# A change to a kernel

A Trainium2 kernel in raw Bass. Each change is traced through the code before it is run; then its result is given, and at the end why.

## The inputs

From the reference program:

~~~python
kernel_name = 'mk_adaln_attn_ffn_d1_seqx_r8_0d0b8c'
~~~

The reference program's inputs, by name, type and shape:

~~~text
x: float32 [64, 32, 512]
itok_B_0_15: int32 [64]
condB_codebook: float32 [64]
L0_cond_weights: float32 [16, 32, 32]
L0_attn_Wq: float32 [512, 4096]
L0_attn_bq: float32 [4096]
L0_attn_Wk: float32 [512, 4096]
L0_attn_bk: float32 [4096]
L0_attn_Wv: float32 [512, 4096]
L0_attn_bv: float32 [4096]
L0_attn_Wo: float32 [4096, 512]
L0_attn_bo: float32 [512]
L0_attn_gq: float32 [4096]
L0_attn_gk: float32 [4096]
L0_cond2_weight: float32 [512, 512]
L0_cond2_scale_log: float32 [512, 4, 1]
L0_cond2_lora_A: float32 [64, 512]
L0_cond2_lora_B: float32 [512, 64]
L0_ffn_A: float32 [8, 16, 512]
L0_ffn_B: float32 [8, 512, 16]
L0_ffn_Wr: float32 [8, 512]
L0_ffn_br: float32 [8]
~~~

## The kernel

This version passes the check below. Parts that the changes do not touch are left out, as marked.

~~~python
from contextlib import ExitStack
import concourse.bass as bass
from concourse import mybir
F32 = mybir.dt.float32
F32R = mybir.dt.float32r
I32 = mybir.dt.int32
ALU = mybir.AluOpType
ACT = mybir.ActivationFunctionType
AX = mybir.AxisListType.X
P = 128
B, C, D = 64, 32, 512
KI = D // P
TOK = B * C
HALF = TOK // 2
NT = TOK // P
NB = P // C
NCH = 4
TC = NT // NCH
CH = TC * P
H = 32
DH = 128
INNER = H * DH
S16 = 16
NP = H // 2
EPS = 1e-6
SCORE_SCALE = 1.0 / DH ** 0.5
G = 4
RANK = 64
LORA_SCALE = 32.0 / RANK
NCODE = 64
E_ = 8
R_ = 16
LR = E_ * R_ + E_
OUT_SCALE = E_ * (32.0 / R_)
BIG = 3.0e38
MAGIC = 12582912.0
LOG2E = 1.4426950408889634
LN2_HI, LN2_LO = 0.693359375, -2.12194440e-4
TAYLOR = [1 / 5040, 1 / 720, 1 / 120, 1 / 24, 1 / 6, 1 / 2, 1.0]
N_QK = 2 * H
N_V = 32
N_ST = N_QK + N_V
QUADS = 8
STEPS = NCH * NP
NG = STEPS // 4
WA = {1: 0, 2: 256, 6: 1024, 5: 1280, 7: 2048, 3: 2560}
WA_LO = {1: 512, 2: 512, 6: 512, 5: 512, 7: 256, 3: 256, 4: 256}
WV = {1: 0, 2: 3072, 5: 1536, 6: 2560, 7: 4096, 4: 5120, 3: 6144}
WV_LO = {1: 512, 2: 1024, 5: 2048, 6: 3584, 7: 4608, 4: 5632, 3: 6656}
def wa_cols(j, h):
    return (3072 + 512 * (h % 2)) if j == 4 else WA[j]
def levels_qk(s):
    return 0 if s < 5 or s > 61 else 2 if s in (8, 17, 26, 35, 44, 53) else 1
def levels_v(s):
    u = s - N_QK
    if u < 4 or u >= 28:
        return {3: 1, 28: 0}.get(u, 0)
    if u >= 24:
        return (4, 3, 3, 2)[u - 24]
    return (3, 2, 3, 2)[u % 4]
def build(nc, x_nat, x_tr, cond_w, cond_idx, codebook, wqk, wv_in, wo_in, vecs, bo, w2, scale_log,
          lora_a, lora_bt, awr, bmat, br, out_t):
    spill = nc.dram_tensor("score_spill", (H, P, NT * C), F32, kind="Internal").ap()
    v_spill = nc.dram_tensor("v_spill", (NP, NT, P, 2 * DH), F32, kind="Internal").ap()
    with ExitStack() as ctx:
        def sb(name, shape, dt=F32):
            return ctx.enter_context(nc.sbuf_tensor(name, shape, dt))
        def sem(name):
            return ctx.enter_context(nc.semaphore(name))
        vec = sb("vec", [P, H, 5])
# ... lines 71 to 100 left out
        with ExitStack() as mem_a:
            xs_hi = mem_a.enter_context(nc.sbuf_tensor("xs_hi", [P, 7, 2, HALF], F32R))
            xs_lo = mem_a.enter_context(nc.sbuf_tensor("xs_lo", [P, 7, 2, HALF], F32R))
            with ExitStack() as mem_qk:
                wa = mem_qk.enter_context(nc.sbuf_tensor("wa", [P, 4096], F32R))
                qk = mem_qk.enter_context(nc.sbuf_tensor("qk", [P, 4096], F32))
            with ExitStack() as mem_v:
                wv = mem_v.enter_context(nc.sbuf_tensor("wv", [P, 7168], F32R))
                vo = mem_v.enter_context(nc.sbuf_tensor("vo", [P, 2, 512], F32))
        with ExitStack() as mem_b:
            wo_main = mem_b.enter_context(nc.sbuf_tensor("wo_main", [P, 14, 2, 1024], F32R))
            wo_tail = mem_b.enter_context(nc.sbuf_tensor("wo_tail", [P, 2, 2, 1024], F32R))
            ot = mem_b.enter_context(nc.sbuf_tensor("ot", [P, 2, 2, 2, CH], F32R))
# ... lines 114 to 129 left out
        update = (qreg[:, 1024:2048], accr[:, 2048:3072])
# ... lines 131 to 140 left out
        pt = qreg[:, 0:2048].rearrange("p (a h t n) -> p a h t n", a=2, h=2, t=TC)
# ... lines 142 to 155 left out
        low_t = qreg[:, 3136:3648]
        def wo_slot(p):
            return wo_main[:, p] if p < 14 else wo_tail[:, p - 14]
        bank = [ctx.enter_context(nc.psum_tensor(f"bank{i}", [P, 512], F32)) for i in range(8)]
        def bank_a(s):
            return bank[4 - 4 * (s % 2)]
        def bank_b(s):
            return bank[5 - 4 * (s % 2)]
        def bank_c(s):
            return bank[6 - 4 * (s % 2)]
        def values(b):
            return vb_first if b == 1 else vb[b % 2]
        def pv_bank(b, h):
            return bank[4 + (2 * b + h) % 3]
        def mix_bank(g, r):
            return bank[4 * (g == 1) + r]
        def mix_block(q, j):
            src = bank[0][q * C:(q + 1) * C, :].rearrange("p (m t j) -> p j t m", m=C // NB, j=NB)[:, j]
            return mixw[j * C:(j + 1) * C, :, j * C + q:(j + 1) * C:NB], src
        ld_cond = sem("ld_cond")
        ld_x = [sem(f"ld_x{c}") for c in range(NCH)]
        ld_vec = sem("ld_vec")
        ld_code = sem("ld_code")
        ld_quant = [sem("ld_quant0"), sem("ld_quant1")]
        ld_awr = sem("ld_awr")
        ld_ffn = sem("ld_ffn")
# ... lines 182 to 184 left out
        ld_v = [sem("ld_v0"), sem("ld_v1")]
# ... lines 186 to 205 left out
        c11_done = sem("c11_done")
# ... lines 207 to 238 left out
        pt_ready = sem("pt_ready")
        pv_done = sem("pv_done")
        o_hi = sem("o_hi")
        o_lo = sem("o_lo")
# ... lines 243 to 259 left out
        def sq_q_lo(s):
            return 4 * s + 1
        def sq_k_hi(s):
            return 4 * s + 2
        def sq_k_lo(s):
            return 4 * s + 3
        def sq_q_hi(s):
            return 4 * s + 4
        SQ_DIRECT = 8
        N_SQ = 4 * N_QK
        def sq_slot(count):
            return sqst[:, (count - 1 - SQ_DIRECT) % 3, :]
        def acc_of(kind, n):
            return acc[:, kind, n * CH:(n + 1) * CH]
        def quad(s):
            return (s - N_QK) // 4
        block = ctx.enter_context(nc.Block())
        @block.sync
        def _(sp):
            def load_x(c):
                sp.dma_start(x_in[c], x_nat[:, c * TC:(c + 1) * TC, :]).then_inc(ld_x[c], 16)
            sp.dma_start(cw, cond_w).then_inc(ld_cond, 16)
            load_x(0)
# ... lines 283 to 288 left out
            def load_raw(h):
                sp.wait_ge(w_lo[1], h)
                sp.wait_ge(w_lo[4], h)
                sp.wait_ge(s_added[3], h)
                sp.wait_ge(s_added[4], h)
                sp.dma_start(wraw[:, 0:1024], wqk[h]).then_inc(ld_raw, 16)
# ... lines 295 to 333 left out
            def store_v(s, c, done):
                u = s - N_QK
                pair, t0 = 2 * (u // 4) + (c // 10 - 1), 8 * (c % 10 - 1) + 2 * (u % 4)
                sp.wait_ge(done, s + 1)
                sp.dma_start(v_spill[pair, t0:t0 + 2].rearrange("t p n -> p t n"),
                             v_out[c].rearrange("p (t n) -> p t n", t=2)).then_inc(v_stored[c], 16)
            def load_scores(q):
                c, g = q // 4, q % 4
                if q >= 2:
                    sp.wait_ge(pt_ready, 4 * (q - 1))
                sp.dma_start(sc[q % 2].rearrange("p (a n) -> p a n", a=8),
                             spill[8 * g:8 * g + 8, :, c * TC * C:(c + 1) * TC * C].rearrange("a p n -> p a n"))\
                  .then_inc(ld_sc[q % 2], 16)
            def load_v(b):
                if b >= 2:
                    sp.wait_ge(pv_done, 2 * b - 2)
                c, p = b // NP, b % NP
                sp.dma_start(values(b), v_spill[p, c * TC:(c + 1) * TC].rearrange("t p n -> p t n"))\
                  .then_inc(ld_v[b % 2], 16)
            def load_wo(p):
                if p >= 2:
                    sp.wait_ge(wo_lo, p - 1)
                sp.dma_start(wo_raw[p % 2], wo_in[p]).then_inc(ld_wo[p % 2], 16)
            for s in range(N_QK, N_ST):
                u = s - N_QK
                if s == N_ST - 5:
                    for j in (1, 2):
                        sp.wait_ge(v_lo[j], QUADS)
# ... lines 362 to 389 left out
                if u % 4 == 0 and u // 4 + 1 < QUADS:
                    load_v_raw(u // 4 + 1, 0)
                    load_v_raw(u // 4 + 1, 1)
            sp.wait_ge(a1_kept, N_ST)
            sp.wait_ge(c11_done, N_ST)
            sp.wait_ge(c22_done, N_ST)
            sp.wait_ge(c12_done, N_ST)
            sp.dma_start(awr_sb, awr).then_inc(ld_awr, 16)
            def load_res(c):
                if c == 0:
                    sp.wait_ge(wo_lo, NP)
                elif c == 1:
                    sp.wait_ge(low_raw, 2)
                else:
                    sp.wait_ge(stored, 16 * KI * (c - 1))
                sp.dma_start(xr[c % 2], x_tr[:, :, c * CH:(c + 1) * CH]).then_inc(ld_res[c % 2], 16)
            def store_out(c, i):
                sp.wait_ge(fin_done, c * KI + i + 1)
                sp.dma_start(out_t[:, i, c * CH:(c + 1) * CH], xr[c % 2][:, i, :]).then_inc(stored, 16)
# ... lines 409 to 433 left out
        def _(pe):
            def warm_up(count):
                for _ in range(count):
                    pe.matmul(bank[7][:, 0:P], rqk[:, 0:P], rqk[:, 0:P], start=True, stop=True)
# ... lines 438 to 441 left out
            for m in range(C // NB):
                ins = pe.matmul(bank[0][:, m * B:(m + 1) * B], cw[:, m * P:(m + 1) * P], onehot, start=True, stop=True)
            ins.then_inc(mix_raw, 1)
            warm_up(13)
            def mix(g):
                n, kt = g // 2, g % 2
                for r, (c, i) in enumerate(((n, kt), (n + 2, kt), (n + 2, kt + 2), (n, kt + 2))):
                    pe.wait_ge(ld_x[c], 16)
                    if g >= 2:
                        pe.wait_ge(x_act, 4 if g == 2 else 12)
                        pe.wait_ge(x_dve, 7 if g == 2 else 21)
                    for t in range(TC):
                        ins = pe.matmul(mix_bank(g, r)[:, t * P:(t + 1) * P], x_in[c][:, t, i * P:(i + 1) * P],
                                        mixw[:, c * TC + t, :], start=True, stop=True)
                    ins.then_inc(mixed, 1)
            def lora(ob):
                pe.matmul(bank[7 if ob % 2 else 3][:, :], lbt[ob // 2][:, ob * P:(ob + 1) * P], la[ob // 2],
                          start=True, stop=True).then_inc(lora_done, 1)
            def product(s, j, dst, first):
                k = 0
# ... lines 462 to 469 left out
                else:
                    for tp in range(2):
                        t = 2 * ((s - N_QK) % 4) + tp
                        for kt in range(2):
                            for xpart, lo in ((xs_hi, 0), (xs_hi, 1), (xs_lo, 0)):
# ... lines 475 to 478 left out
                                k += 1
                ins.then_inc(p_done[j], 1)
            def weights(s, j):
                if s < N_QK:
                    if s % 2 == 0 and j != 2 and j != 5:
                        pe.wait_ge(w_lo[j], s // 2 + 1)
                elif s % 4 == 0:
                    pe.wait_ge(v_lo[j], quad(s) + 1)
            def p1(s):
                weights(s, 1)
                if s < 2:
                    pe.wait_ge(x_act, 8 * s + 5)
                    pe.wait_ge(x_dve, 14 * s + 9)
                elif s <= N_QK + 1:
                    pe.wait_ge(sq_ready, sq_k_lo(s - 2))
                else:
                    pe.wait_ge(c21_done, s - 1)
                product(s, 1, bank_a(s), True)
            def p2(s):
                weights(s, 2)
                if s < 2:
                    pe.wait_ge(x_act, 8 * s + 8)
                    pe.wait_ge(x_dve, 14 * s + 13)
                if s >= 2:
                    pe.wait_ge(c11_done, s - 1)
                product(s, 2, bank_c(s), True)
            def p6(s):
                weights(s, 6)
                if s < 2:
                    pe.wait_ge(t_lo, 8 * s + 7)
                pe.wait_ge(a1_kept, s + 1)
                product(s, 6, bank_a(s), False)
            def p5(s):
                weights(s, 5)
                if s < 2:
                    pe.wait_ge(w_lo[6], 1)
                    pe.wait_ge(t_lo, 8 * s + 5)
                if s >= 2:
                    pe.wait_ge(c12_done, s - 1)
                product(s, 5, bank_b(s), True)
            def p7(s):
                weights(s, 7)
                if s < 2:
                    pe.wait_ge(t_lo, 8 * s + 6)
                pe.wait_ge(a2_kept, s + 1)
                product(s, 7, bank_a(s), False)
            def p4(s):
                weights(s, 4)
                if s < 2:
                    pe.wait_ge(t_lo, 8 * s + 8)
                pe.wait_ge(a3_kept, s + 1)
                product(s, 4, bank_a(s), False)
            def p3(s):
                weights(s, 3)
                pe.wait_ge(c22_done, s + 1)
                product(s, 3, bank_b(s), False)
            def scores_lo(s):
                pe.wait_ge(gq_lo, s + 1)
                pe.wait_ge(c21_done, s + 1)
                if s == 3:
                    pe.wait_ge(lora_used, 1)
                elif s >= 1:
                    pe.wait_ge(kept_lo, s)
                for t in range(TC):
                    ins = pe.matmul(bank[3][:, t * P:(t + 1) * P], blk["q_lo", s % 2][:, t * P:(t + 1) * P],
                                    blk["k_lo", s % 2][:, t * P:(t + 1) * P], start=True, stop=True)
                ins.then_inc(s_lo, 1)
            def scores_hi(s):
                pe.wait_ge(gq_hi, s + 1)
                pe.wait_ge(c22_done, s + 1)
                if s == 3:
                    pe.wait_ge(lora_used, 2)
                elif s >= 1:
                    pe.wait_ge(kept_hi, s)
                for t in range(TC):
                    ins = pe.matmul(bank[7][:, t * P:(t + 1) * P], blk["q_hi", s % 2][:, t * P:(t + 1) * P],
                                    blk["k_hi", s % 2][:, t * P:(t + 1) * P], start=True, stop=True)
                ins.then_inc(s_hi, 1)
            def norm_sums():
                pe.wait_ge(acc_done, N_SQ - SQ_DIRECT)
                pe.wait_ge(kept_lo, N_QK)
                for t in range(NT):
                    pe.matmul(bank[3][:, t:t + 1], acc[:, 0, t * P:(t + 1) * P], ones[:, 0:1], start=True, stop=True)
                pe.wait_ge(kept_hi, N_QK)
                for j in range(NB):
                    keys = acc[:, 1, :].rearrange("p (t n) -> p t n", t=NT)[:, :, j * C:(j + 1) * C]
                    ins = pe.matmul(bank[7][j * C:(j + 1) * C, :].rearrange("p (t k) -> p t k", t=NT), ones[:, 0:C], keys,
                                    start=True, stop=True)
                ins.then_inc(stat_done, 1)
            pe.wait_ge(mix_done, NB * NB)
            mix(0)
# ... lines 570 to 584 left out
                    lora(1)
                p7(s)
                p1(s + 1)
                p2(s + 1)
                if s == 3:
                    pe.wait_ge(ld_quant[0], 48)
                    pe.wait_ge(kept_lo, 3)
                    lora(0)
                p4(s)
                if s >= 1:
                    scores_hi(s - 1)
                p3(s)
            def pv(b, h):
                q = 2 * b + h
                if h == 0:
                    pe.wait_ge(ld_v[b % 2], 16 * (b // 2 + 1))
                    pe.wait_ge(pt_ready, b + 1)
                if q >= 3:
                    pe.wait_ge(o_lo, q - 2)
                elif q == 0:
                    pe.wait_ge(c21_done, N_ST - 1)
                elif q == 1:
                    pe.wait_ge(c12_done, N_ST - 1)
                else:
                    pe.wait_ge(c11_done, N_ST - 1)
                for t in range(TC):
                    ins = pe.matmul(pv_bank(b, h)[:, t * P:(t + 1) * P], values(b)[:, t, h * DH:(h + 1) * DH],
                                    pt[:, b % 2, h, t, :], start=True, stop=True)
                ins.then_inc(pv_done, 1)
            scores_lo(N_QK - 1)
            p5(N_QK)
            scores_hi(N_QK - 1)
            p6(N_QK)
            for s in range(N_QK, N_ST):
                if s > N_QK:
                    p6(s)
                    p5(s)
                if s + 1 < N_ST:
                    p1(s + 1)
                else:
                    pv(0, 0)
                if s == N_QK:
                    norm_sums()
                if s == N_QK + 2:
                    pe.wait_ge(ld_quant[1], 48)
                    pe.wait_ge(var_ready, 2)
                    lora(2)
                    lora(3)
                p7(s)
                if s + 1 < N_ST:
                    p2(s + 1)
                else:
                    pv(0, 1)
                p4(s)
                p3(s)
            def project_out(b):
                c, p = b // NP, b % NP
                if c == 0:
                    pe.wait_ge(wo_lo, p + 1)
                pe.wait_ge(o_lo, 2 * b + 2)
                for i in range(KI):
                    if b == 0:
                        pe.wait_ge((c21_done, c12_done, c11_done, lora_used)[i], 4 if i == 3 else N_ST)
                    elif p == 0:
                        pe.wait_ge(res_done, KI * (c - 1) + i + 1)
                    k = 0
                    for h in range(2):
                        col = h * D + i * P
                        for wpart, opart in ((0, 0), (0, 1), (1, 0)):
                            ins = pe.matmul(bank[i][:, :], wo_slot(p)[:, wpart, col:col + P], ot[:, b % 2, opart, h, :],
                                            start=(p == 0 and k == 0), stop=(p == NP - 1 and k == 5))
                            k += 1
                    if p == NP - 1:
                        ins.then_inc(o_sum, 1)
                    elif i == KI - 1:
                        ins.then_inc(o_done, 1)
            def low_product(half):
                pe.wait_ge(w_eff_done, 2)
                pe.wait_ge(ld_awr, 16)
                if half == 0:
                    pe.wait_ge(lora_used, 4)
                else:
                    pe.wait_ge(low_ready, 1)
                for i in (2 * half, 2 * half + 1):
                    for ob in range(KI):
                        at = (ob % 2) * D + i * P
                        ins = pe.matmul(bank[7][:, (i % 2) * LR:(i % 2 + 1) * LR], qf[ob // 2][:, at:at + P],
                                        awr_sb[:, ob, :], start=(ob == 0), stop=(ob == KI - 1))
                ins.then_inc(low_raw, 1)
            def job_bank(c, k):
                return bank[(7, 4, 5, 6, 7, 4, 5)[k]] if c == NCH - 1 else bank[7]
            def low_rank(c, half):
# ... lines 677 to 684 left out
                for t in (2 * half, 2 * half + 1):
                    for i in range(KI):
                        ins = pe.matmul(job_bank(c, half)[:, (t % 2) * LR:(t % 2 + 1) * LR],
                                        xr[c % 2][:, i, t * P:(t + 1) * P], lowmat[:, i, :],
                                        start=(i == 0), stop=(i == KI - 1))
                ins.then_inc(rl_done, 1)
            def transpose_low(c):
                pe.wait_ge(low_scaled, c + 1)
                for t in range(TC):
                    ins = pe.transpose(job_bank(c, 2)[:, t * P:(t + 1) * P], low_s[:, t, :], ident[:, :])
                ins.then_inc(lowt_raw, 1)
            def expert(c, i):
                if i == 0:
                    pe.wait_ge(ld_ffn, 48)
                    pe.wait_ge(lowt_done, c + 1)
                elif c < NCH - 1:
                    pe.wait_ge(fin_done, KI * c + i)
                pe.matmul(job_bank(c, 3 + i)[:, :], b_sb[:, i * P:(i + 1) * P], low_t, start=True, stop=True)\
                  .then_inc(fin_raw, 1)
            for b in range(STEPS):
                c, p = b // NP, b % NP
                if b >= 1:
                    pv(b, 0)
                    pv(b, 1)
                    project_out(b - 1)
                if b in (4, 6):
                    low_product(b // 2 - 2)
                if c >= 1:
                    if p in (2, 3):
                        low_rank(c - 1, p - 2)
                    if p == 6:
                        transpose_low(c - 1)
                    if p in (8, 9, 10, 11):
                        expert(c - 1, p - 8)
            project_out(STEPS - 1)
            low_rank(NCH - 1, 0)
# ... lines 721 to 725 left out
        def _(act):
            act.dma_start(idx_i[:, :], cond_idx).then_inc(ld_cond, 16)
            act.dma_start(cb[:, :], codebook).then_inc(ld_code, 16)
            act.dma_start(sl[:, :], scale_log).then_inc(ld_code, 16)
            act.dma_start(vec[:, :, :], vecs).then_inc(ld_vec, 16)
            act.wait_ge(const_done, 1)
            act.activation(qn[:, 0:1], ones[:, 0:1], ACT.Copy)
# ... lines 733 to 786 left out
            def x_differences(g):
                n, kt = g // 2, g % 2
                cols = slice(n * CH, (n + 1) * CH)
                for j, slot, made in ((1, 5, 2), (3, 7, 4), (2, 6, 5), (4, 4, 7)):
                    act.wait_ge(x_dve, 7 * g + made)
                    act.activation(xs_hi[:, slot - 1, kt, cols], tt[g % 2][j], ACT.Copy).then_inc(t_hi, 1)
            def keep_a1(s):
                act.wait_ge(p_done[1], s + 1)
                if s >= 1:
                    act.wait_ge(c11_done, s)
                if s < N_QK:
                    act.activation(a1, bank_a(s)[:, :], ACT.Identity, bias=vec[:, s // 2, 0:1], scale=1.0).then_inc(a1_kept, 1)
                else:
                    act.activation(a1, bank_a(s)[:, :], ACT.Copy).then_inc(a1_kept, 1)
            def keep_a2(s):
                act.wait_ge(p_done[6], s + 1)
                if s >= 2:
                    act.wait_ge(c12_done, s - 1)
                if s < N_QK:
                    act.activation(a2[s % 2], bank_a(s)[:, :], ACT.Identity, bias=vec[:, s // 2, 0:1], scale=1.0).then_inc(a2_kept, 1)
                else:
                    act.activation(a2[s % 2], bank_a(s)[:, :], ACT.Copy).then_inc(a2_kept, 1)
            def keep_a3(s):
                act.wait_ge(p_done[7], s + 1)
                if s >= 1:
                    act.wait_ge(c22_done, s)
                if s < N_QK:
                    act.activation(a3, bank_a(s)[:, :], ACT.Identity, bias=vec[:, s // 2, 1:2], scale=1.0).then_inc(a3_kept, 1)
                else:
                    act.activation(a3, bank_a(s)[:, :], ACT.Copy).then_inc(a3_kept, 1)
            def square(count, kind, n, src, bias):
                if count <= SQ_DIRECT:
                    dst = acc_of(kind, n)
                else:
                    if count > SQ_DIRECT + 3:
                        act.wait_ge(acc_done, count - SQ_DIRECT - 3)
                    dst = sq_slot(count)
                if bias is None:
                    act.activation(dst, src, ACT.Square).then_inc(sq_ready, 1)
                else:
                    act.activation(dst, src, ACT.Square, bias=bias, scale=1.0).then_inc(sq_ready, 1)
            def gain(name, s, ready):
                q = blk[name, s % 2]
                act.activation(q, q, ACT.Copy, scale=vec[:, s // 2, 3:4]).then_inc(ready, 1)
            def last_q(s):
                act.wait_ge(c12_done, s + 1)
                square(sq_q_hi(s), 0, s % 2 + 2, blk["q_hi", s % 2], None)
# ... lines 834 to 847 left out
            for s in range(N_QK):
# ... lines 849 to 852 left out
                else:
                    keep_a2(s)
                    last_q(s - 1)
                    gain("q_hi", s - 1, gq_hi)
                act.wait_ge(c11_done, s + 1)
                square(sq_q_lo(s), 0, s % 2, blk["q_lo", s % 2], None)
                gain("q_lo", s, gq_lo)
# ... lines 860 to 887 left out
            def split_o(p):
                act.wait_ge(ld_wo[p % 2], 16 * (p // 2 + 1))
                if p == 0:
                    act.wait_ge(p_done[1], N_ST)
                elif p == 1:
                    act.wait_ge(p_done[3], N_ST)
                    act.wait_ge(c22_done, N_ST)
                act.activation(wo_slot(p)[:, 0, :], wo_raw[p % 2], ACT.Copy).then_inc(wo_hi, 1)
            split_v(6, 0)
# ... lines 897 to 926 left out
                if r == 3 and q + 1 < QUADS:
                    split_v(4, q + 1)
                if s == N_ST - 2:
                    split_o(0)
                if s == N_QK + 1:
                    act.wait_ge(var_ready, 1)
                    act.activation(qn[:, :], qv1n[:, :], ACT.Sqrt).then_inc(std_ready, 1)
                    act.wait_ge(var_ready, 2)
                    act.activation(kn, kv, ACT.Sqrt).then_inc(std_ready, 1)
                if s == N_ST - 4:
                    act.wait_ge(sm_shift, 1)
                    act.activation(sc[0], sc[0], ACT.Exp).then_inc(sm_exp, 1)
            def out_hi(b, h):
                act.wait_ge(pv_done, 2 * b + h + 1)
                if h == 0 and b == 1:
                    act.wait_ge(v_stored[11], 16 * N_V)
                    act.wait_ge(v_stored[22], 16 * N_V)
                if h == 0 and b >= 2:
                    if (b - 2) % NP == NP - 1:
                        act.wait_ge(o_sum, KI * ((b - 2) // NP + 1))
                    else:
                        act.wait_ge(o_done, b - 1 - (b - 2) // NP)
                act.activation(ot[:, b % 2, 0, h, :], pv_bank(b, h)[:, :], ACT.Identity,
                               bias=vec[:, 2 * (b % NP) + h, 2:3], scale=1.0).then_inc(o_hi, 1)
            def low_keep(half):
                act.wait_ge(low_raw, half + 1)
                act.activation(lowmat[:, 2 * half:2 * half + 2, :], bank[7][:, 0:2 * LR].rearrange("p (i n) -> p i n", i=2),
                               ACT.Copy).then_inc(low_ready, 1)
            def expert_exp(c):
                act.wait_ge(logit_shift, c + 1)
                act.activation(lex, lex, ACT.Exp).then_inc(logit_exp, 1)
            def keep_lowt(c):
                act.wait_ge(lowt_raw, c + 1)
                if c >= 1:
                    act.wait_ge(fin_raw, KI * c)
                act.activation(low_t, (bank[5] if c == NCH - 1 else bank[7])[:, :], ACT.Copy).then_inc(lowt_done, 1)
            for b in range(STEPS):
                c, p = b // NP, b % NP
# ... lines 965 to 982 left out
        def _(pool):
# ... lines 984 to 991 left out
            def add_qk(k, h):
                a11, a12, a21, a22 = (wraw[:, i * 256:(i + 1) * 256] for i in range(4))
                s2, s1, s3, s4 = (wraw[:, 1024 + i * 256:1280 + i * 256] for i in range(4))
                if k == 1:
                    pool.wait_ge(ld_raw, 16 * (h + 1))
                    if h >= 1:
                        pool.wait_ge(w_lo[6], h)
                    pool.tensor_tensor(s1, a21, a22, ALU.add).then_inc(s_added[1], 1)
                if k == 2:
                    pool.wait_ge(s_added[1], h + 1)
                    pool.tensor_tensor(s2, s1, a11, ALU.subtract).then_inc(s_added[2], 1)
                if k == 3:
                    if h >= 1:
                        pool.wait_ge(w_lo[7], h)
                    pool.tensor_tensor(s3, a11, a21, ALU.subtract).then_inc(s_added[3], 1)
                if k == 4:
                    pool.wait_ge(s_added[2], h + 1)
                    if h >= 1:
                        pool.wait_ge(w_lo[3], h)
                    pool.tensor_tensor(s4, a12, s2, ALU.subtract).then_inc(s_added[4], 1)
            def add_v(q):
                a11, a12, a21, a22 = (wraw[:, i * 512:(i + 1) * 512] for i in range(4))
# ... lines 1014 to 1018 left out
                else:
                    for j in (6, 5, 7, 3):
                        pool.wait_ge(v_lo[j], q)
                pool.tensor_tensor(s1, a21, a22, ALU.add).then_inc(sv_added[1], 1)
                pool.wait_ge(sv_added[1], q + 1)
                pool.tensor_tensor(s2, s1, a11, ALU.subtract).then_inc(sv_added[2], 1)
                pool.tensor_tensor(s3, a11, a21, ALU.subtract).then_inc(sv_added[3], 1)
                pool.wait_ge(sv_added[2], q + 1)
                pool.tensor_tensor(s4, a12, s2, ALU.subtract).then_inc(sv_added[4], 1)
            for k in (1, 2, 3, 4):
                add_qk(k, 0)
            def t_low(g):
                n, kt = g // 2, g % 2
                cols = slice(n * CH, (n + 1) * CH)
                for i, (j, slot) in enumerate(((1, 5), (3, 7), (2, 6), (4, 4))):
                    pool.wait_ge(t_hi, 4 * g + i + 1)
                    pool.tensor_tensor(xs_lo[:, slot - 1, kt, cols], tt[g % 2][j], xs_hi[:, slot - 1, kt, cols].bitcast(F32),
                                       ALU.subtract).then_inc(t_lo, 1)
            def add_square(count, kind, n):
                if count <= SQ_DIRECT:
                    return
                pool.wait_ge(sq_ready, count)
                if count > SQ_DIRECT + 8:
                    pool.wait_ge(acc_done, count - SQ_DIRECT - 8)
                a = acc_of(kind, n)
                pool.tensor_tensor(a, a, sq_slot(count), ALU.add).then_inc(acc_done, 1)
            for g in range(4):
                t_low(g)
# ... lines 1047 to 1064 left out
            def low_v(j, q):
                pool.wait_ge(v_hi[j], q + 1)
                pool.tensor_tensor(wv[:, WV_LO[j]:WV_LO[j] + 512], v_raw[j], wv[:, WV[j]:WV[j] + 512].bitcast(F32),
                                   ALU.subtract).then_inc(v_lo[j], 1)
            def scale_scores(q):
                pool.wait_ge(ld_sc[q % 2], 16 * (q // 2 + 1))
                c = q // 4
                v = sc[q % 2].rearrange("p (h n) -> p h n", h=8)
                keys = rqk[:, c * TC * C:(c + 1) * TC * C].unsqueeze(1).broadcast_to([P, 8, TC * C])
                pool.tensor_tensor(v, v, keys, ALU.mult).then_inc(sm_scaled, 1)
            def normalise(q):
                pool.wait_ge(sm_rinv, q + 1)
                v = sc[q % 2].rearrange("p (m k) -> p m k", k=C)
                pool.tensor_tensor(v, v, rinv[:, :].unsqueeze(2).broadcast_to([P, C, C]), ALU.mult).then_inc(p_ready, 1)
# ... lines 1079 to 1089 left out
            def low_o(p):
                pool.wait_ge(wo_hi, p + 1)
                pool.tensor_tensor(wo_slot(p)[:, 1, :], wo_raw[p % 2], wo_slot(p)[:, 0, :].bitcast(F32), ALU.subtract)\
                    .then_inc(wo_lo, 1)
# ... lines 1094 to 1103 left out
        def _(dve):
            chained = [0]
            def link(ins):
                chained[0] += 1
                ins.then_inc(chain, 1)
                dve.wait_ge(chain, chained[0])
# ... lines 1110 to 1114 left out
            def low_qk(g, h):
                col, n, src = {1: (0, 512, 0), 6: (1024, 512, 1024), 7: (2048, 256, 1536), 3: (2560, 256, 1792),
                               4: (3072 + 512 * (h % 2), 256, 768)}[g]
                dve.wait_ge(w_hi[g], h + 1)
                dve.tensor_tensor(wa[:, col + n:col + 2 * n], wraw[:, src:src + n], wa[:, col:col + n].bitcast(F32),
                                  ALU.subtract).then_inc(w_lo[g], 1)
            def low_v(j):
                dve.wait_ge(v_hi[j], 1)
                if j in (2, 5, 6):
                    dve.wait_ge(p_done[{2: 5, 5: 7, 6: 4}[j]], N_QK)
                dve.tensor_tensor(wv[:, WV_LO[j]:WV_LO[j] + 512], v_raw[j], wv[:, WV[j]:WV[j] + 512].bitcast(F32),
                                  ALU.subtract).then_inc(v_lo[j], 1)
            def code_steps():
                dve.wait_ge(ld_code, 32)
                link(dve.tensor_reduce(cbmax[:, 0:1], cb[:, :], AX, ALU.max, apply_absolute_value=True))
                link(dve.tensor_scalar(cbmax[:, 0:1], cbmax[:, 0:1], 1e-8, None, ALU.max))
                link(dve.reciprocal(cbmax[:, 1:2], cbmax[:, 0:1]))
                link(dve.tensor_scalar(cb[:, :], cb[:, :], cbmax[:, 1:2], None, ALU.mult))
                link(dve.tensor_tensor(step[:, 0:NCODE - 1], cb[:, 1:NCODE], cb[:, 0:NCODE - 1], ALU.subtract))
                link(dve.tensor_tensor(thr_t[:, 0:NCODE - 1], cb[:, 1:NCODE], cb[:, 0:NCODE - 1], ALU.add))
                link(dve.memset(thr[:, 0:1], -BIG))
                link(dve.memset(thr[:, NCODE:NCODE + 1], BIG))
                link(dve.tensor_scalar(thr[:, 1:NCODE], thr_t[:, 0:NCODE - 1], 0.5, None, ALU.mult))
            def code_order(s):
                while s >= 1:
                    mid, low, high = thr[:, s:NCODE:2 * s], thr[:, 0:NCODE:2 * s], thr[:, 2 * s:NCODE + 1:2 * s]
                    link(dve.tensor_tensor(mid, mid, low, ALU.max))
                    link(dve.tensor_tensor(mid, mid, high, ALU.min))
                    s //= 2
# ... lines 1144 to 1170 left out
                def low(slot, src):
                    dve.tensor_tensor(xs_lo[:, slot - 1, kt, cols], src, xs_hi[:, slot - 1, kt, cols].bitcast(F32),
                                      ALU.subtract).then_inc(x_dve, 1)
# ... lines 1174 to 1189 left out
            def normalised(ob):
                half, at = ob // 2, slice((ob % 2) * D, (ob % 2 + 1) * D)
                rows, kept = qv[half][:, at], update[half][:, at]
                dve.wait_ge(lora_done, ob + 1)
                dve.tensor_scalar(kept, bank[7 if ob % 2 else 3][:, :], LORA_SCALE, None, ALU.mult).then_inc(lora_used, 1)
                dve.wait_ge(lora_used, ob + 1)
                link(dve.tensor_tensor(rows, rows, kept, ALU.add))
                v = rows.rearrange("p (g n) -> p g n", g=G)
                link(dve.tensor_tensor(v, v, grec[:, ob * G:(ob + 1) * G].unsqueeze(2).broadcast_to([P, G, P]), ALU.mult))
            def first_level(half):
                link(dve.tensor_scalar(qf[half], qv[half], 0.0, cb[:, 0:1], ALU.mult, ALU.add))
            def level(half, t):
                link(dve.tensor_scalar(qm, qv[half], thr[:, t + 1:t + 2], step[:, t:t + 1], ALU.is_gt, ALU.mult))
                link(dve.tensor_tensor(qf[half], qf[half], qm, ALU.add))
            def effective(half):
                link(dve.tensor_tensor(qf[half], qf[half], qv[half], ALU.subtract))
                link(dve.tensor_tensor(qf[half], qf[half], qv[half], ALU.add))
                v = qf[half].rearrange("p (m n) -> p m n", n=P)
                scales = gscale[:, 8 * half:8 * half + 8].unsqueeze(2).broadcast_to([P, 8, P])
                link(dve.tensor_tensor(v, v, scales, ALU.mult))
                dve.tensor_tensor(qf[half], qf[half], update[half], ALU.add).then_inc(w_eff_done, 1)
# ... lines 1211 to 1224 left out
            def block_11(s):
                dve.wait_ge(p_done[2], s + 1)
                dve.wait_ge(a1_kept, s + 1)
                if s < N_QK:
                    dst = blk["q_lo", s % 2]
                else:
                    dst = v_out[11]
                    if s == N_QK:
                        dve.wait_ge(s_hi, N_QK)
                    else:
                        dve.wait_ge(v_stored[11], 16 * (s - N_QK))
                dve.tensor_tensor(dst, bank_c(s)[:, :], a1, ALU.add).then_inc(c11_done, 1)
            def block_22(s):
                dve.wait_ge(p_done[5], s + 1)
                dve.wait_ge(a3_kept, s + 1)
                if s < N_QK:
                    dst = blk["k_hi", s % 2]
                else:
                    dst = v_out[22]
                    if s > N_QK:
                        dve.wait_ge(v_stored[22], 16 * (s - N_QK))
                dve.tensor_tensor(dst, bank_b(s)[:, :], a3, ALU.add).then_inc(c22_done, 1)
            def block_12(s):
                dve.wait_ge(p_done[3], s + 1)
                dve.wait_ge(a2_kept, s + 1)
                if s < N_QK:
                    dst = blk["q_hi", s % 2]
                else:
                    dst = v_out[12]
                    if s == N_QK:
                        dve.wait_ge(acc_done, N_SQ - SQ_DIRECT)
                    else:
                        dve.wait_ge(v_stored[12], 16 * (s - N_QK))
                dve.tensor_tensor(dst, bank_b(s)[:, :], a2[s % 2], ALU.add).then_inc(c12_done, 1)
            x_blocks(0)
            low_qk(1, 0)
# ... lines 1261 to 1325 left out
            def inverse_root(a, y, z):
                link(dve.reciprocal(y, y))
                link(dve.tensor_tensor(z, y, y, ALU.mult))
                link(dve.scalar_tensor_tensor(out=z, in0=z, scalar=-0.5, in1=a, op0=ALU.mult, op1=ALU.mult))
                link(dve.scalar_tensor_tensor(out=y, in0=z, scalar=1.5, in1=y, op0=ALU.add, op1=ALU.mult))
            def variances():
                dve.wait_ge(stat_done, 1)
                for i in range(2):
                    dve.wait_ge(spilled[i], 8 * H)
                dve.tensor_scalar(qv1n[:, :], bank[3][:, 0:NT], 1.0 / INNER, EPS, ALU.mult, ALU.add).then_inc(var_ready, 1)
                dve.tensor_scalar(kv, bank[7][:, :], 1.0 / INNER, EPS, ALU.mult, ALU.add).then_inc(var_ready, 1)
            def norms():
                dve.wait_ge(std_ready, 1)
                inverse_root(qv1n[:, :], qn[:, :], qn2[:, :])
                link(dve.tensor_scalar(qn[:, :], qn[:, :], SCORE_SCALE, None, ALU.mult))
                dve.wait_ge(std_ready, 2)
                inverse_root(kv, kn, kn2)
                dve.tensor_tensor(rqk[:, :].rearrange("p (t k) -> p t k", k=C), kn.rearrange("p (t k) -> p t k", k=C),
                                  qn[:, :].unsqueeze(2).broadcast_to([P, NT, C]), ALU.mult).then_inc(rqk_ready, 1)
            def shift(q):
                v = sc[q % 2].rearrange("p (m k) -> p m k", k=C)
                dve.wait_ge(sm_scaled, q + 1)
                link(dve.tensor_reduce(mx[:, :], v, AX, ALU.max))
                dve.tensor_tensor(v, v, mx[:, :].unsqueeze(2).broadcast_to([P, C, C]), ALU.subtract).then_inc(sm_shift, 1)
            def invert(q):
                v = sc[q % 2].rearrange("p (m k) -> p m k", k=C)
                dve.wait_ge(sm_exp, q + 1)
                if q >= 1:
                    dve.wait_ge(p_ready, q)
                link(dve.tensor_reduce(rsum[:, :], v, AX, ALU.add))
                dve.reciprocal(rinv[:, :], rsum[:, :]).then_inc(sm_rinv, 1)
            def transpose_p(b):
                q = b // 4
                dve.wait_ge(p_ready, q + 1)
                if b >= 2:
                    dve.wait_ge(pv_done, 2 * b - 2)
                else:
                    dve.wait_ge(pt_zero, 1)
                for j in range(NB):
                    rows = slice(j * C, (j + 1) * C)
                    src = sc[q % 2][rows, (b % 4) * 256:(b % 4 + 1) * 256].rearrange("p (h t k) -> p h t k", h=2, t=TC)
                    ins = dve.transpose(pt[rows, b % 2, :, :, j * C:(j + 1) * C], src)
                ins.then_inc(pt_ready, 1)
            def low_o():
                dve.wait_ge(wo_hi, 1)
                dve.tensor_tensor(wo_slot(0)[:, 1, :], wo_raw[0], wo_slot(0)[:, 0, :].bitcast(F32), ALU.subtract)\
                   .then_inc(wo_lo, 1)
            taken = 0
# ... lines 1374 to 1395 left out
                    level(1, taken)
                    taken += 1
                if u == 28:
                    shift(0)
                if u == 29:
                    effective(1)
                if u == 30:
                    transpose_p(0)
                    low_o()
                if u == 31:
                    transpose_p(1)
            assert taken == NCODE - 1
            def out_lo(b, h):
                dve.wait_ge(o_hi, 2 * b + h + 1)
                dve.scalar_tensor_tensor(out=ot[:, b % 2, 1, h, :], in0=pv_bank(b, h)[:, :],
                                         scalar=vec[:, 2 * (b % NP) + h, 2:3], in1=ot[:, b % 2, 0, h, :].bitcast(F32),
                                         op0=ALU.add, op1=ALU.subtract).then_inc(o_lo, 1)
            def residual(c):
                dve.wait_ge(ld_res[c % 2], 16 * (c // 2 + 1))
                if c == 0:
                    dve.wait_ge(ld_ffn, 32)
                for i in range(KI):
                    dve.wait_ge(o_sum, KI * c + i + 1)
                    a = xr[c % 2][:, i, :]
                    dve.scalar_tensor_tensor(out=a, in0=bank[i][:, :], scalar=bo_sb[:, i:i + 1], in1=a,
                                             op0=ALU.add, op1=ALU.add).then_inc(res_done, 1)
            def keep_low(c, half):
                dve.wait_ge(rl_done, 2 * c + half + 1)
                src = bank[4] if half and c == NCH - 1 else bank[7]
                dve.tensor_copy(rl[:, 2 * half:2 * half + 2, :], src[:, 0:2 * LR].rearrange("p (t n) -> p t n", t=2))\
                   .then_inc(rl_kept, 1)
            def logits(c):
                dve.wait_ge(rl_kept, 2 * c + 2)
                logit = rl[:, :, E_ * R_:LR]
                link(dve.tensor_tensor(lex, logit, br_sb[:, :].unsqueeze(1).broadcast_to([P, TC, E_]), ALU.add))
                link(dve.tensor_reduce(lmx, lex, AX, ALU.max))
                dve.tensor_tensor(lex, lex, lmx.unsqueeze(2).broadcast_to([P, TC, E_]), ALU.subtract).then_inc(logit_shift, 1)
            def expert_scores(c):
                dve.wait_ge(logit_exp, c + 1)
                link(dve.tensor_reduce(lsum, lex, AX, ALU.add))
                link(dve.reciprocal(linv, lsum))
                link(dve.scalar_tensor_tensor(out=lex, in0=lex, scalar=OUT_SCALE,
                                              in1=linv.unsqueeze(2).broadcast_to([P, TC, E_]),
                                              op0=ALU.mult, op1=ALU.mult))
                dve.tensor_tensor(low_s.rearrange("p t (e r) -> p t e r", e=E_),
                                  rl[:, :, 0:E_ * R_].rearrange("p t (e r) -> p t e r", e=E_),
                                  lex.unsqueeze(3).broadcast_to([P, TC, E_, R_]), ALU.mult).then_inc(low_scaled, 1)
            def add_expert(c, i):
                dve.wait_ge(fin_raw, KI * c + i + 1)
                a = xr[c % 2][:, i, :]
                src = bank[(6, 7, 4, 5)[i]] if c == NCH - 1 else bank[7]
                dve.tensor_tensor(a, src[:, :], a, ALU.add).then_inc(fin_done, 1)
            for b in range(STEPS):
                c, p = b // NP, b % NP
# ... lines 1450 to 1476 left out
def kernel(**inputs):
# ... lines 1478 to 1508 left out
    for name, v in laid.items():
        v = np.ascontiguousarray(v)
        arrays[f"in_{name}"] = v
        args.append(nc.dram_tensor(f"in_{name}", v.shape, mybir.dt.from_np(v.dtype), kind="ExternalInput").ap())
    out = nc.dram_tensor("out_t", (P, KI, TOK), F32, kind="ExternalOutput").ap()
# ... lines 1514 to 1518 left out
~~~

## The check

Each version is built for the chip and then run in the instruction-level simulator with its race detector on. The run must end, and the outputs must be finite and agree with the reference within bounds. A version can fail by a data race, a semaphore race, a deadlock, NaN or inf, wrong values, a read of memory that it has not written, or a refusal by the build. The simulator fills memory that was never written with NaN and refuses most reads of bytes that still belong to an earlier tile.

## Change 1, to the kernel above

~~~diff
--- before.py
+++ after.py
@@ -165,8 +165,11 @@
             return bank[6 - 4 * (s % 2)]
         def values(b):
             return vb_first if b == 1 else vb[b % 2]
-        def pv_bank(b, h):
-            return bank[4 + (2 * b + h) % 3]
+        pv_bank = (bank[4], bank[5])
+        def pv_part(r, h):
+            return pv_bank[r][:, h * 256:(h + 1) * 256].rearrange("p (t n) -> p t n", t=TC)
+        def ot_part(o, r):
+            return o.rearrange("p (t r n) -> p r t n", t=TC, r=2)[:, r]
         def mix_bank(g, r):
             return bank[4 * (g == 1) + r]
         def mix_block(q, j):
@@ -594,23 +597,23 @@
                 if s >= 1:
                     scores_hi(s - 1)
                 p3(s)
-            def pv(b, h):
-                q = 2 * b + h
-                if h == 0:
-                    pe.wait_ge(ld_v[b % 2], 16 * (b // 2 + 1))
-                    pe.wait_ge(pt_ready, b + 1)
-                if q >= 3:
-                    pe.wait_ge(o_lo, q - 2)
-                elif q == 0:
+            def pv(b):
+                pe.wait_ge(ld_v[b % 2], 16 * (b // 2 + 1))
+                pe.wait_ge(pt_ready, b + 1)
+                if b >= 1:
+                    pe.wait_ge(o_lo, 4 * b)
+                else:
                     pe.wait_ge(c21_done, N_ST - 1)
-                elif q == 1:
                     pe.wait_ge(c12_done, N_ST - 1)
-                else:
-                    pe.wait_ge(c11_done, N_ST - 1)
-                for t in range(TC):
-                    ins = pe.matmul(pv_bank(b, h)[:, t * P:(t + 1) * P], values(b)[:, t, h * DH:(h + 1) * DH],
-                                    pt[:, b % 2, h, t, :], start=True, stop=True)
-                ins.then_inc(pv_done, 1)
+                for h in range(2):
+                    for t in range(TC):
+                        for d in range(2):
+                            for r in range(2):
+                                rows = slice(r * 64, (r + 1) * 64)
+                                out = pv_bank[r][d * 64:(d + 1) * 64, (h * TC + t) * 64:(h * TC + t + 1) * 64]
+                                ins = pe.matmul(out, values(b)[rows, t, h * DH + d * 64:h * DH + (d + 1) * 64],
+                                                pt[rows, b % 2, h, t, r * 64:(r + 1) * 64], start=True, stop=True)
+                    ins.then_inc(pv_done, 1)
             scores_lo(N_QK - 1)
             p5(N_QK)
             scores_hi(N_QK - 1)
@@ -621,8 +624,6 @@
                     p5(s)
                 if s + 1 < N_ST:
                     p1(s + 1)
-                else:
-                    pv(0, 0)
                 if s == N_QK:
                     norm_sums()
                 if s == N_QK + 2:
@@ -634,14 +635,14 @@
                 if s + 1 < N_ST:
                     p2(s + 1)
                 else:
-                    pv(0, 1)
+                    pv(0)
                 p4(s)
                 p3(s)
             def project_out(b):
                 c, p = b // NP, b % NP
                 if c == 0:
                     pe.wait_ge(wo_lo, p + 1)
-                pe.wait_ge(o_lo, 2 * b + 2)
+                pe.wait_ge(o_lo, 4 * b + 4)
                 for i in range(KI):
                     if b == 0:
                         pe.wait_ge((c21_done, c12_done, c11_done, lora_used)[i], 4 if i == 3 else N_ST)
@@ -704,8 +705,7 @@
             for b in range(STEPS):
                 c, p = b // NP, b % NP
                 if b >= 1:
-                    pv(b, 0)
-                    pv(b, 1)
+                    pv(b)
                     project_out(b - 1)
                 if b in (4, 6):
                     low_product(b // 2 - 2)
@@ -946,8 +946,9 @@
                         act.wait_ge(o_sum, KI * ((b - 2) // NP + 1))
                     else:
                         act.wait_ge(o_done, b - 1 - (b - 2) // NP)
-                act.activation(ot[:, b % 2, 0, h, :], pv_bank(b, h)[:, :], ACT.Identity,
-                               bias=vec[:, 2 * (b % NP) + h, 2:3], scale=1.0).then_inc(o_hi, 1)
+                for r in range(2):
+                    act.activation(ot_part(ot[:, b % 2, 0, h, :], r), pv_part(r, h), ACT.Identity,
+                                   bias=vec[:, 2 * (b % NP) + h, 2:3], scale=1.0).then_inc(o_hi, 1)
             def low_keep(half):
                 act.wait_ge(low_raw, half + 1)
                 act.activation(lowmat[:, 2 * half:2 * half + 2, :], bank[7][:, 0:2 * LR].rearrange("p (i n) -> p i n", i=2),
@@ -1406,10 +1407,11 @@
                     transpose_p(1)
             assert taken == NCODE - 1
             def out_lo(b, h):
-                dve.wait_ge(o_hi, 2 * b + h + 1)
-                dve.scalar_tensor_tensor(out=ot[:, b % 2, 1, h, :], in0=pv_bank(b, h)[:, :],
-                                         scalar=vec[:, 2 * (b % NP) + h, 2:3], in1=ot[:, b % 2, 0, h, :].bitcast(F32),
-                                         op0=ALU.add, op1=ALU.subtract).then_inc(o_lo, 1)
+                for r in range(2):
+                    dve.wait_ge(o_hi, 4 * b + 2 * h + r + 1)
+                    dve.scalar_tensor_tensor(out=ot_part(ot[:, b % 2, 1, h, :], r), in0=pv_part(r, h),
+                                             scalar=vec[:, 2 * (b % NP) + h, 2:3], in1=ot_part(ot[:, b % 2, 0, h, :].bitcast(F32), r),
+                                             op0=ALU.add, op1=ALU.subtract).then_inc(o_lo, 1)
             def residual(c):
                 dve.wait_ge(ld_res[c % 2], 16 * (c // 2 + 1))
                 if c == 0:
~~~

### Trace

1. Hunks in order.
- `pv_bank` becomes the pair (bank[4], bank[5]). `pv_part(r, h)` is a 256-column half of bank 4+r, viewed [P,4,64]. `ot_part` picks 64-column groups of a 512-wide row.
- `pv(b)` replaces `pv(b, h)`. It has new waits and loops over h, t, d, r with 64-row by 64-column tiles, and `pv_done` still rises once per h.
- In the last V step, `pv(0, 0)` is removed and `pv(0, 1)` becomes `pv(0)`.
- `project_out` waits for `o_lo` 4b+4. The main loop calls `pv(b)`.
- `out_hi` and `out_lo` each issue two instructions per (b, h), so `o_hi` and `o_lo` rise by four per b.

2. Is the reduced product the same sum? Old: 128 key rows against 128 query columns for each t. `transpose_p` writes only rows j*32..j*32+31 into columns j*32..j*32+31, and `pt_zero` is awaited for the rest. Columns 0..63 therefore need rows 0..63 only, and columns 64..127 need rows 64..127. The new code pairs `rows` with the columns `r * 64:(r + 1) * 64`. The dropped products are all zero, so the values agree.

3. Layout. For h=0, t=0, r=0, the output is bank 4 columns 0..63. For h=0, t=3 it is 192..255. For h=1, t=3 it is 448..511. `pv_part(r, 1)` reads 256..511 as t=4, n=64. `ot_part` on 512 columns takes t*128 + r*64 + n. Both sides are [P,4,64], and column t*128 + r*64 + n is the query column as before. The partitions are d*64.., with weight columns h*128 + d*64... These match.

4. Are the tiles legal? Starts at partition 0 or 64 are allowed positions. N=64 fits one bank. The two row tiles r=0 and r=1 go to banks 4 and 5, so different row tiles never share a bank. d=0 and d=1 use disjoint partitions of one bank as column tiles. Every matmul has start=True and nothing accumulates, and the Trainium skill's page on PSUM says a first_mm matmul clears bits, not data. The h=0 data therefore survives the h=1 matmuls.

5. Entry to banks 4 and 5 for b=0. `bank_a(94)` is bank[4], `bank_b(94)` is bank[5], and `bank_c(94)` is bank[6]. Step 95 uses banks 0, 1, 2. `pv(0)` waits for `c21_done` 95 and `c12_done` 95, the counts the old q=0 and q=1 used for those same banks. The dropped `c11_done` wait guarded bank 6, which pv no longer writes. This closes.

6. Reuse for b>=1. `pv(1)` waits for `o_lo` 4, and `pv(63)` for 252. `out_lo` increments 2 (r) × 2 (h) = 4 per b, each after its `o_hi`. All ACT and DVE reads of b-1 are then complete before b is written.

7. Other counters. `out_lo` waits for `o_hi` 4b+2h+r+1: b=0 gives 1, 2, 3, 4, and b=63, h=1, r=1 gives 256 = 4*64. `project_out(63)` waits for `o_lo` 256. `load_v` and `transpose_p` wait for `pv_done` 2b-2, and `pv_done` still gains two per b. The pt and values slots of b are free once both h groups of b are complete.

8. Could the new order stall? `pv(b)` needs `out_lo(b-1)`, which needs `out_hi(b-1)`, which needs `project_out(b-3)` through `o_done` or `o_sum`. PE issues that two rounds earlier. The printed waits hold no cycle. The call order in the ACT and DVE loops is left out.

9. Last chunk: `job_bank` uses banks 4, 5, 6 after `project_out(STEPS - 1)`. Some waits of `low_rank` are left out, but PE has already passed `o_lo` 256 in `project_out(63)`, so no pv reader of banks 4 or 5 remains.

10. What happens inside one b between the two h groups? PE issues the h=0 matmuls, the last one carrying `ins.then_inc(pv_done, 1)`, and goes straight on to the h=1 matmuls. No wait stands between them. For b=1:
- After h=0, `pv_done` is 3.
- `out_hi(1, 0)` waits for `pv_done` 2*1+0+1 = 3, then reads `pv_part(0, 0)`, bank 4 columns 0..255, all 128 partitions.
- PE at that moment may be writing h=1, columns 256..511 of banks 4 and 5, in all four quadrants.

The bytes are disjoint, but the bank and quadrants are the same.

11. Does anything else order that pair? `out_hi(1, 0)` also waits for `v_stored` counts and, for b>=2, for `o_done` or `o_sum` of b-2. Those concern ot slots and earlier projections, not the h=1 matmuls of b. `pv_done` 2b+2 is awaited only by `out_hi(b, 1)`. So the ACT read of bank 4 and the PE write of bank 4 are unordered for every b. The Trainium skill's PSUM page makes a TensorE write against a ScalarE read in one bank and quadrant a collision even at disjoint columns, and asks for guards by bank rather than address. The old code put q and q+1 in different banks of three, so an h=1 write never met an h=0 read.

12. ACT against DVE. `out_lo(b, 0)` with r=0 starts at `o_hi` 4b+1 and reads bank 4. ACT goes on to bank 5, then to bank 4 again for h=1 once `pv_done` is 2b+2. No ACT wait refers to `o_lo`, so if DVE lags, both read bank 4 at once. Likewise the h=0 DVE reads may overlap h=1 matmuls, since their only wait is `o_hi`. These are further unordered same-bank pairs.

13. Operand legality. The ScalarE output is a [P,4,64] stepped view in SBUF with a PSUM input. The DVE instruction has one PSUM tensor, one SBUF tensor and a [P,1] scalar. Both are legal. `ot_part` halves together cover all 512 columns before `project_out` reads them at `o_lo` 4b+4.

14. Weighing. Arithmetic, layout, bank entry, bank reuse and counts all close. The one fault is the pair of h groups sharing banks 4 and 5: `pv_done` releases ACT onto a bank that PE is still writing, beginning at b=0, with no ordering wait. The lesser ACT and DVE overlap is the same kind. The expected report is a PSUM bank conflict. The remaining doubt is whether the detector judges by bank or only by bytes, since the bytes never overlap.

Verdict before the run: it fails with a data race (chance of passing: 14 in 100).

### Result

The version failed with a data race.

~~~text
PsumBankConflict: PSUM bank conflict (core 0): DVE READ(bank4) and the earlier Activation READ(bank4) both use PSUM bank 4, partitions 0-31, and nothing orders them: the earlier instruction is Activation instruction #1036 and engine DVE is only synchronized with Activation instructions through #1034.
Prior Instruction I-14888 : ACT Activation wait:S[pv_done]>=2 out=[dt.float32r@ot_set+512:[[4096, 128], [128, 4], [1, 64]]] in=[dt.float32@bank4_set+256:[[512, 128], [1, 256]], dt.float32@vec_set+7:[[160, 128], [1, 1]], 1, 0] func=ActivationFunctionType.Identity  update:S[o_hi]++1
Current Instruction I-19524 : DVE TensorScalarPtr wait:S[o_hi]>=1 out=[dt.float32r@ot_set+1024:[[4096, 128], [128, 4], [1, 64]]] in=[dt.float32@bank4_set:[[512, 128], [1, 256]], dt.float32@vec_set+2:[[160, 128], [1, 1]], dt.float32@ot_set:[[4096, 128], [128, 4], [1, 64]]] op0=AluOpType.add reverse0=False op1=AluOpType.subtract reverse1=False apply_transpose=False is_tensor_scalar_addr=False is_scalar_tensor_tensor=True is_tensor_tensor_scan=False negate_second_output=False  update:S[o_lo]++1
~~~

## Trying a fix

Step 12 found it: ACT's h=1 read of bank4 (`bank4_set+256`, `pv_done` 2) is unordered against DVE's h=0 read, which waits only for `o_hi` 1. Step 10's PE/ACT overlap needs curing too, so each call must own one bank.

~~~diff
--- before.py
+++ after.py
@@ -937,15 +937,15 @@
                     act.wait_ge(sm_shift, 1)
                     act.activation(sc[0], sc[0], ACT.Exp).then_inc(sm_exp, 1)
-            def out_hi(b, h):
-                act.wait_ge(pv_done, 2 * b + h + 1)
-                if h == 0 and b == 1:
+            def out_hi(b, r):
+                act.wait_ge(pv_done, 2 * b + 2)
+                if r == 0 and b == 1:
                     act.wait_ge(v_stored[11], 16 * N_V)
                     act.wait_ge(v_stored[22], 16 * N_V)
-                if h == 0 and b >= 2:
+                if r == 0 and b >= 2:
                     if (b - 2) % NP == NP - 1:
                         act.wait_ge(o_sum, KI * ((b - 2) // NP + 1))
                     else:
                         act.wait_ge(o_done, b - 1 - (b - 2) // NP)
-                for r in range(2):
+                for h in range(2):
                     act.activation(ot_part(ot[:, b % 2, 0, h, :], r), pv_part(r, h), ACT.Identity,
                                    bias=vec[:, 2 * (b % NP) + h, 2:3], scale=1.0).then_inc(o_hi, 1)
@@ -1407,7 +1407,7 @@
                     transpose_p(1)
             assert taken == NCODE - 1
-            def out_lo(b, h):
-                for r in range(2):
-                    dve.wait_ge(o_hi, 4 * b + 2 * h + r + 1)
+            def out_lo(b, r):
+                dve.wait_ge(o_hi, 4 * b + 2 * r + 2)
+                for h in range(2):
                     dve.scalar_tensor_tensor(out=ot_part(ot[:, b % 2, 1, h, :], r), in0=pv_part(r, h),
                                              scalar=vec[:, 2 * (b % NP) + h, 2:3], in1=ot_part(ot[:, b % 2, 0, h, :].bitcast(F32), r),
~~~

ACT starts after both PE groups; DVE enters bank 4 or 5 only after ACT's two reads there, and `pv(b + 1)` follows all four `o_lo` increments. `pv(b)` has no wait between its groups, so the later `pv_done` count adds no cycle. Each pair of calls still gives four increments. The risk is in left-out loops: a caller using the old meaning or count of `h`, or a hidden hazard later on; likely small. Chance of passing: 82 in 100.

The patched version passed the check.

The pass confirms that the bank-by-bank order clears every reported conflict; it does not prove each hunk alone, and the patched version was not run on a chip. The patch cures the fault. It gives up ACT reading h=0 results while PE runs the h=1 matmuls. "so each call must own one bank" is too strong: DVE waiting for `o_hi` 4b+4 would also order the two readers.

## Why change 1 failed

The rule comes from the Trainium skill's PSUM page and the message: two engines may not be in one bank and quadrant at once, even both reading and at disjoint columns.

Before the change each (b, h) had one ACT read of its bank. DVE's `o_hi` wait covered that read, and PE's `o_lo` wait held back the bank's next use.

A chip could be harmed where the two reads overlap in time: the page measures ScalarE read with VectorE read raising `PSUM_COLLISION` and returning mostly wrong data. This kernel on a chip: not run.

The trace in hindsight. Step 12 found the reported pair: "No ACT wait refers to `o_lo`, so if DVE lags, both read bank 4 at once."

Step 14 is false in "The one fault is the pair of h groups". Steps 10 to 12 give three unordered pairs: PE with ACT, PE with DVE, and ACT with DVE. The message names the last, which the step calls "lesser".

Its "beginning at b=0", like "for every b" in step 11, rests on left-out calls. In the left-out lines ACT's last V step has `act.wait_ge(p_done[4], s + 1)`, and PE issues that step's `p4(s)` after `pv(0)`, so ACT is already behind `pv(0)`. That is why no PE pair was reported there.

From b=1 the printed lines leave the PE pair unordered (not reported). In the patched version the wait for `pv_done` 2b+2 orders it. Step 11 is also false in "`pv_done` 2b+2 is awaited only by `out_hi(b, 1)`": `load_v(b + 2)` and `transpose_p(b + 2)` wait for the same count. Those waits are on SP and DVE, and ACT waits for nothing issued behind them before `out_hi(b, 0)`, so they do not order the pair. The result settles the doubt about bank or bytes: the checker judges by bank.

To carry over. When one PSUM bank comes to hold several pieces, list the visits that PE, ACT and DVE make to it. For every two visits by different engines to the same bank and quadrant, reads included, find the waits that put one after the other, in either order. A wait that covers only the piece being read may leave a visit to another piece unordered.
